# A change to a kernel

A Trainium2 kernel in raw Bass. Each change is traced through the code before it is run; then its result is given, and at the end why.

## The inputs

The reference program's inputs, by name, type and shape:

~~~text
x: float32 [512, 512]
src: int32 [8704]
dst: int32 [8704]
edge_type_4: int32 [8704]
edge_weight: float32 [8704]
L0_gnn_Wqkv: float32 [1536, 512]
L0_gnn_bqkv: float32 [1536]
L0_gnn_Wo: float32 [512, 512]
L0_gnn_bo: float32 [512]
L0_gnn_W1: float32 [512, 512]
L0_gnn_b1: float32 [512]
L0_gnn_g1: float32 [512]
L0_gnn_beta1: float32 [512]
L0_gnn_g2: float32 [512]
L0_gnn_beta2: float32 [512]
L1_gnn_W: float32 [512, 512]
L1_gnn_b: float32 [512]
L2_gnn_self_W: float32 [512, 512]
L2_gnn_self_b: float32 [512]
L2_gnn_rel_W: float32 [4, 512, 512]
L2_gnn_rel_b: float32 [4, 512]
L2_gnn_ln1_w: float32 [512]
L2_gnn_ln1_b: float32 [512]
L2_gnn_W1: float32 [512, 1024]
L2_gnn_b1: float32 [1024]
L2_gnn_W2: float32 [1024, 512]
L2_gnn_b2: float32 [512]
L2_gnn_ln2_w: float32 [512]
L2_gnn_ln2_b: float32 [512]
L3_gnn_Wq: float32 [512, 512]
L3_gnn_Wk: float32 [512, 512]
L3_gnn_Wv: float32 [512, 512]
L3_gnn_Wo: float32 [512, 512]
L3_gnn_ln1_g: float32 [512]
L3_gnn_ln1_b: float32 [512]
L3_gnn_ln2_g: float32 [512]
L3_gnn_ln2_b: float32 [512]
L3_gnn_W1: float32 [512, 256]
L3_gnn_b1: float32 [256]
L3_gnn_W2: float32 [256, 512]
L3_gnn_b2: float32 [512]
~~~

## The kernel

This version passes the check below. Parts that the changes do not touch are left out, as marked.

~~~python
from contextlib import ExitStack
import numpy as np
import concourse.bass as bass
from concourse import mybir
F32, F32R = mybir.dt.float32, mybir.dt.float32r
F16, BF16 = mybir.dt.float16, mybir.dt.bfloat16
I32, U32, U16 = mybir.dt.int32, mybir.dt.uint32, mybir.dt.uint16
ALU = mybir.AluOpType
ACT = mybir.ActivationFunctionType
AX_X = mybir.AxisListType.X
P = 128
N = 512
D = 512
# ... lines 14 to 29 stand in the diff
MASK = 1e9
# ... lines 31 to 37 stand in the diff
           + [("w3_q", K, D), ("w3_k", K, D), ("w3_v", K, D), ("w3_o", K, D), ("w3_1", K, D // 2), ("w3_2", K // 2, D)])
W = {name: n for n, (name, _, _) in enumerate(WEIGHTS)}
QUARTERS = [(n, k) for n, (_, ks, _) in enumerate(WEIGHTS) for k in range(ks)]
def psum_plan():
# ... lines 42 to 47 left out
            use(("score", a, m), m % 3)
            use(("probT", a, m), 3 + m % 3)
        for p in range(HEADS // 2):
            use(("mix", a, p), 6 + p % 2)
# ... lines 52 to 58 stand in the diff
    for s in range(3):
        for b in range(8):
            use(("counts", s, b), b)
    attention(0)
    tiles("o0", 0)
    tiles("turn0", 4)
    tiles("countsT", 0)
# ... lines 66 to 84 left out
    tiles("o3", 0)
    tiles("turn4", 4)
    tiles("hid3", 0, 2)
    tiles("f3", 4)
    return plan
PLAN = psum_plan()
# ... lines 91 to 98 stand in the diff
        def sb(name, shape, dt):
            return ctx.enter_context(nc.sbuf_tensor(name, shape, dt))
        def region(*phases):
            made = {}
            for phase in phases[:-1]:
                with ExitStack() as c:
                    for name, shape, dt in phase:
                        made[name] = c.enter_context(nc.sbuf_tensor(name, shape, dt))
            for name, shape, dt in phases[-1]:
                made[name] = sb(name, shape, dt)
            return made
        def sem(name):
# ... lines 111 to 131 stand in the diff
        std = sb("std", [P, 40], F32)
        rstd = sb("rstd", [P, 40], F32)
        peak = sb("peak", [P, 2 * ITEMS], F32)
        total = sb("total", [P, 2 * ITEMS], F32)
# ... lines 136 to 183 stand in the diff
            eng.wait_ge(full[b], n + 1)
        def wait_freed(eng, name):
            b, n = PLAN[name]
            eng.wait_ge(free[b], n + 1)
        def frees(ins, name):
            ins.then_inc(free[PLAN[name][0]], 1)
            return ins
        def ps(name):
            return bank[PLAN[name][0]]
        def chainer(eng, semaphore):
            count = [0]
            def link(ins):
                count[0] += 1
                ins.then_inc(semaphore, 1)
                eng.wait_ge(semaphore, count[0])
            return link
        block = ctx.enter_context(nc.Block())
        def piece(n, k):
            name, _, width = WEIGHTS[n]
            return weights[name][k * P:(k + 1) * P, :]
# ... lines 204 to 222 stand in the diff
                    eng.wait_ge(s["w_low"], q - 2)
                width = WEIGHTS[n][2]
# ... lines 225 to 237 stand in the diff
                eng.dma_start(out.rearrange("(i p) d -> p i d", p=P)[:, i, :], x[:, i, :]).then_inc(s["stored"], 16)
            eng.wait_ge(s["stored"], 16 * T)
        @block.gpsimd
        def _(pool):
            link = chainer(pool, s["pool_chain"])
            def cast(n):
                name, ks, width = WEIGHTS[n]
                if n >= WSLOTS:
                    before = WEIGHTS[n - WSLOTS][0]
                    if before in W_LAST:
                        wait_full(pool, W_LAST[before])
                    else:
                        pool.wait_ge(s["rel_used"], int(before[-1]) + 1)
# ... lines 251 to 308 stand in the diff
            def residual(L, src, slot, loads, use):
                pool.wait_ge(ld_par[slot], 16 * loads)
                for i in range(T):
                    use(i)
                    pool.tensor_tensor(y[:, i, :], src[:, i, :], par[:, slot, :], ALU.add).then_inc(s["res_ready"], 1)
            residual(1, h, 4, 1, lambda i: pool.wait_ge(s["normed"], i + 1))
            cast(6)
            for i in range(T):
                pool.wait_ge(s["cph_ready"], i + 1)
                pool.tensor_tensor(cpl[:, i, :], call[:, i, :], cph[:, i, :], ALU.subtract).then_inc(s["cpl_ready"], 1)
# ... lines 319 to 340 left out
        def _(pe):
# ... lines 342 to 345 left out
            def finish(mm, name):
                mm.then_inc(full[PLAN[name][0]], 1)
            def product(name, left, right, ks=K, start=True, stop=True):
                for k in range(ks):
# ... lines 350 to 352 left out
                    mm = pe.matmul(ps(name)[:], ah, bh, start=False, stop=stop and k == ks - 1)
                return mm
            def w_ready(n):
                pe.wait_ge(s["w_low"], QUARTERS.index((n, WEIGHTS[n][1] - 1)) + 1)
            def w_tile(n, c=None):
                def get(k):
                    cut = slice(0, WEIGHTS[n][2]) if c is None else slice(c * P, (c + 1) * P)
                    return wh[n % WSLOTS][:, k, cut], wl[n % WSLOTS][:, k, cut]
                return get
            def t_tile(i=None):
                cut = slice(0, N) if i is None else slice(i * P, (i + 1) * P)
                return lambda k: (th[:, k, cut], tl[:, k, cut])
            def chunk(c, total_c, sweep, slot, names, first, last, counted):
# ... lines 366 to 372 stand in the diff
                if not last:
                    mm.then_inc(s[f"hot_used{sweep}"], 1)
            def sweep(w, blocks, before, names):
                for name in names:
                    begin(name)
                for slot in range(RING):
                    chunk(slot, before + slot + 1, w, slot, names, slot == 0, False, True)
                with pe.Fori(1, blocks - 1) as b:
                    for slot in range(RING):
                        chunk(None, b * RING + (before + slot + 1), w, slot, names, False, False, True)
                for slot in range(RING):
                    c = (blocks - 1) * RING + slot
                    chunk(c, before + c + 1, w, slot, names, False, slot == RING - 1, True)
# ... lines 386 to 391 left out
            def rows(name, w, ready, ks=K):
# ... lines 393 to 397 left out
            def turn(t, src, ln):
                for i in range(T):
                    pe.wait_ge(s["normed"], 4 * ln + i + 1)
                    begin((f"turn{t}", i))
                    for f in range(K):
                        mm = pe.transpose(ps((f"turn{t}", i))[:, f * P:(f + 1) * P], src[:, i, f * P:(f + 1) * P], ident[:])
                    finish(mm, (f"turn{t}", i))
            def attention(a, base):
# ... lines 406 to 408 left out
                for m in range(ITEMS + 5):
# ... lines 410 to 415 left out
                    if 2 <= m < ITEMS + 2:
# ... lines 417 to 419 left out
                        for j in range(T):
                            mm = pe.transpose(ps(("probT", a, t))[:, j * P:(j + 1) * P], sp[:, t % 4, j * P:(j + 1) * P], ident[:])
                        finish(mm, ("probT", a, t))
                    t = m - 4
                    if t >= 0 and t % (2 * T) == 2 * T - 1:
# ... lines 425 to 428 left out
                        begin(name)
                        for j in range(T):
                            for e in range(2):
                                hd = 2 * p + e
# ... lines 433 to 446 stand in the diff
            rows("o0", 3, tt(4))
            turn(0, h, 0)
            for i in range(T):
                begin(("countsT", i))
                pe.wait_ge(s["call_ready"], T)
                for j in range(T):
                    mm = pe.transpose(ps(("countsT", i))[:, j * P:(j + 1) * P], call[:, j, i * P:(i + 1) * P], ident[:])
# ... lines 454 to 457 left out
            for f in range(K):
                begin(("z1", f))
                cut = slice(f * P, (f + 1) * P)
# ... lines 461 to 464 left out
            def gathered(r):
                pe.wait_ge(s["countl_ready"], T * (r + 1))
                for f in range(K):
                    begin(("z2", r, f))
                    cut = slice(f * P, (f + 1) * P)
# ... lines 470 to 472 left out
                for k in range(T):
                    pe.matmul(ps(("z2", r, 4))[:], ones[:], countl[:, k, :], start=k == 0, stop=False)
                    mm = pe.matmul(ps(("z2", r, 4))[:], ones[:], counth[:, k, :], start=False, stop=k == T - 1)
                finish(mm, ("z2", r, 4))
            def spread(r):
                w_ready(7 + r)
                pe.wait_ge(s["zh_ready"], K * (r + 1))
                pe.wait_ge(s["zl_ready"], K * (r + 1))
                for i in range(T):
# ... lines 482 to 484 left out
                    cut = slice(i * P, (i + 1) * P)
                    mm = product(name, lambda k: (zh[:, r % 2, k, cut], zl[:, r % 2, k, cut]), w_tile(7 + r), K, start=r == 0, stop=False)
                mm.then_inc(s["rel_used"], 1)
# ... lines 488 to 497 left out
            pe.wait_ge(s["ld_rel"], 64)
# ... lines 499 to 510 left out
            for i in range(T):
                name, cut = ("f2", i), slice(i * P, (i + 1) * P)
# ... lines 513 to 525 left out
            for i in range(T):
                name, cut = ("f3", i), slice(i * P, (i + 1) * P)
# ... lines 528 to 530 left out
        def _(act):
            link = chainer(act, s["act_chain"])
            def load_par(slot, name):
                act.dma_start(par[:, slot, :], rows_of[name].to_broadcast([P, D])).then_inc(ld_par[slot], 16)
            def high(name, dst, semaphore):
                wait_full(act, name)
                act.copy(dst, ps(name)[:]).then_inc(semaphore, 1)
            def turned(t):
                for i in range(T):
                    wait_full(act, (f"turn{t}", i))
                    act.copy(th[:, :, i * P:(i + 1) * P], ps((f"turn{t}", i))[:].rearrange("p (f n) -> p f n", f=K)).then_inc(s["th_ready"], 1)
# ... lines 542 to 546 left out
            def attention(a, base):
                for m in range(ITEMS + 3):
                    if m < ITEMS:
                        act.wait_ge(s["peaked"], base + m + 1)
                        c = base + m
                        act.activation(sp[:, m % 4, :], sp[:, m % 4, :], ACT.Exp, bias=peak[:, c:c + 1], scale=-1.0,
                                       accum_out=total[:, c:c + 1]).then_inc(s["exped"], 1)
                    t = m - 3
                    if t >= 0:
# ... lines 556 to 559 left out
                        frees(act.copy(probT[:, hd % 4, :, i * P:(i + 1) * P],
                                       ps(("probT", a, t))[:].rearrange("p (j n) -> p j n", j=T)), ("probT", a, t))
                        wait_freed(act, ("probT", a, t))
                        act.sem_inc(s["probT_ready"], 1)
                    if m >= 12 and (m - 12) % (2 * T) == 0:
                        mixed(a, (m - 12) // (2 * T))
# ... lines 566 to 590 stand in the diff
                    if c:
                        act.wait_ge(s["unpacked"], 8 * c)
                    frees(act.copy(packed[:, i, :], ps(("counts", c, i))[:]), ("counts", c, i))
                for i in range(T):
                    for pair in range(2):
                        n = 8 * c + 2 * i + pair
                        slot = 2 * (i % 2) + pair
                        wait_freed(act, ("counts", c, 4 * pair + i))
# ... lines 599 to 602 left out
                        act.activation(hi[:, slot, :], hi[:, slot, :], ACT.Identity, bias=const[:, 2:3]).then_inc(s["hi_ready"], 1)
# ... lines 604 to 608 left out
            for i in range(T):
                act.wait_ge(s["log_in"], i + 1)
                act.activation(logc[:, i, :], logc[:, i, :], ACT.Ln).then_inc(s["log_ready"], 1)
# ... lines 612 to 615 left out
            for i in range(T):
                act.copy(cph[:, i, :], call[:, i, :]).then_inc(s["cph_ready"], 1)
            act.wait_ge(s["res_ready"], 8)
# ... lines 619 to 634 left out
            for i in range(T):
                act.wait_ge(s["normed"], 4 * 3 + i + 1)
                act.copy(rowh2[:, i, :], x[:, i, :]).then_inc(s["rowh_ready"], 1)
            def count_high(r):
                if r:
                    wait_full(act, ("z2", r - 1, 4))
                for i in range(T):
                    act.copy(counth[:, i, :], counts[:, r // 2, r % 2, i, :]).then_inc(s["counth_ready"], 1)
            def z_high(r):
# ... lines 644 to 648 left out
                if r == 0:
                    act.wait_ge(s["deg_zero"], 2)
                frees(act.copy(deg_rows[32 * r:32 * r + 1, :], ps(("z2", r, 4))[32 * r:32 * r + 1, :]), ("z2", r, 4))
                wait_freed(act, ("z2", r, 4))
                act.sem_inc(s["degr_ready"], 1)
# ... lines 654 to 673 left out
            act.wait_ge(s["res_ready"], 16)
# ... lines 675 to 682 left out
            for f in range(K):
                wait_freed(act, ("k3", f))
                act.sem_inc(s["k_ready"], 1)
# ... lines 686 to 688 left out
            for f in range(2):
# ... lines 690 to 692 left out
                act.copy(hidh[:, f, :], hidden[:, f, :]).then_inc(s["hidh_ready"], 1)
# ... lines 694 to 696 left out
        def _(dve):
            link = chainer(dve, s["dve_chain"])
            def low(name, dst, highs, count, done):
# ... lines 700 to 702 left out
                dve.sem_inc(done, 1)
            def turned(t, n):
                for i in range(T):
                    cut = slice(i * P, (i + 1) * P)
# ... lines 707 to 716 left out
            def apply(L, i, t, gain=None, shift=None, to=None):
# ... lines 718 to 720 left out
                if gain is None:
                    dve.tensor_scalar(to, t, mv[:, c, 0:1], rstd[:, c:c + 1], ALU.subtract, ALU.mult).then_inc(s["normed"], 1)
# ... lines 723 to 726 left out
            def apply_and_add(L, gain, shift):
                for i in range(T):
                    apply(L, i, y[:, i, :], gain, shift)
                    dve.wait_ge(s["normed"], 4 * L + i + 1)
                    link(dve.tensor_tensor(y[:, i, :], y[:, i, :], x[:, i, :], ALU.add))
# ... lines 732 to 803 stand in the diff
                frees(dve.tensor_tensor(v[:, i, :], ps(("v0", i))[:], par[:, 0, :], ALU.add), ("v0", i))
                wait_freed(dve, ("v0", i))
                dve.sem_inc(s["v_ready"], 1)
            def unpack(c, i, n_ready, tile):
                for pair in range(2):
# ... lines 809 to 812 left out
                    if c:
                        dve.tensor_tensor(pk, pk, lo, ALU.add).then_inc(s["digits_added"], 1)
                        dve.wait_ge(s["digits_added"], n_ready + (pair - 8))
                        dve.scalar_tensor_tensor(out=lo, in0=hi[:, slot, :], scalar=-BASE, in1=pk, op0=ALU.mult, op1=ALU.add)
                        dve.tensor_tensor(up, up, hi[:, slot, :], ALU.add).then_inc(s["unpacked"], 1)
                    else:
                        dve.scalar_tensor_tensor(out=lo, in0=hi[:, slot, :], scalar=-BASE, in1=pk, op0=ALU.mult, op1=ALU.add)
                        dve.tensor_copy(up, hi[:, slot, :]).then_inc(s["unpacked"], 1)
            before = 0
            for c in range(3):
                w = 1 + c
                if c == 0:
# ... lines 825 to 842 stand in the diff
                        dve.wait_ge(s["unpacked"], 8 * c)
                    frees(dve.tensor_copy(packed[:, 4 + i, :], ps(("counts", c, 4 + i))[:]), ("counts", c, 4 + i))
            for i in range(T):
                unpack(2, i, 16 + 2 * i + 1, i)
            def attention(a, base, mask):
                for m in range(ITEMS + 1):
                    if m < ITEMS:
# ... lines 850 to 853 left out
                        if m == 0:
                            dve.wait_ge(s["bias_loaded" if a == 0 else "bias3_ready"], 16 if a == 0 else T)
# ... lines 856 to 858 left out
                        dve.sem_inc(s["peaked"], 1)
                    if m >= 1:
# ... lines 861 to 864 left out
                        if mask is None:
                            ins = dve.tensor_scalar(sp[:, t % 4, :], sp[:, t % 4, :], scale[:, c:c + 1], None, ALU.mult)
                        else:
                            ins = dve.tensor_scalar(sp[:, t % 4, :], sp[:, t % 4, :], scale[:, c:c + 1], mask(t % T), ALU.mult, ALU.mult)
                        ins.then_inc(s["scaled"], 1)
# ... lines 870 to 880 left out
            for i in range(T):
# ... lines 882 to 884 left out
                dve.sem_inc(s["call_ready"], 1)
            for i in range(T):
                dve.wait_ge(s["res_ready"], i + 1)
# ... lines 888 to 895 left out
            for i in range(T):
# ... lines 897 to 899 left out
                dve.sem_inc(s["log_in"], 1)
# ... lines 901 to 904 left out
                dve.sem_inc(s["deg_ready"], 1)
# ... lines 906 to 914 left out
            for i in range(T):
                cut = slice(i * P, (i + 1) * P)
# ... lines 917 to 978 left out
            def hid_low(f, count):
                dve.wait_ge(s["hidh_ready"], count)
                dve.tensor_tensor(hidl[:, f, :], hidden[:, f % 4, :], hidh[:, f, :], ALU.subtract).then_inc(s["hidl_ready"], 1)
            for f in range(8):
                hid_low(f, f + 1)
            for i in range(T):
                dve.wait_ge(s["res_ready"], 12 + i + 1)
# ... lines 986 to 991 left out
            for f in range(K):
# ... lines 993 to 995 left out
                dve.sem_inc(s["q_ready"], 1)
            for i in range(T):
# ... lines 998 to 1000 left out
                dve.sem_inc(s["v_ready"], 1)
# ... lines 1002 to 1012 left out
            for i in range(T):
                dve.wait_ge(s["res_ready"], 16 + i + 1)
# ... lines 1015 to 1019 left out
def kernel(**inputs):
# ... lines 1021 to 1024 left out
    def give(name, a):
        a = np.ascontiguousarray(a)
        arrays[name] = a
        return nc.dram_tensor(name, a.shape, mybir.dt.from_np(a.dtype), kind="ExternalInput").ap()
# ... lines 1029 to 1034 stand in the diff
        weights[f"w0_{part}"] = qkv[:, n * D:(n + 1) * D]
    weights["w0_o"] = give("w0_o", get["L0_gnn_Wo"].T)
    weights["w0_1"] = give("w0_1", get["L0_gnn_W1"].T)
    weights["w1"] = give("w1", get["L1_gnn_W"])
    weights["w2_self"] = give("w2_self", get["L2_gnn_self_W"])
    rel = give("w2_rel", get["L2_gnn_rel_W"])
# ... lines 1041 to 1050 left out
    rows_of = {name: give(name, row(a)) for name, a in {
        "b0_v": get["L0_gnn_bqkv"][2 * D:], "b0_o": get["L0_gnn_bo"], "b0_1": get["L0_gnn_b1"],
        "g0_1": get["L0_gnn_g1"], "c0_1": get["L0_gnn_beta1"], "g0_2": get["L0_gnn_g2"], "c0_2": get["L0_gnn_beta2"],
        "b1": get["L1_gnn_b"], "b2_self": get["L2_gnn_self_b"], "b2_2": get["L2_gnn_b2"],
        "g2_1": get["L2_gnn_ln1_w"], "c2_1": get["L2_gnn_ln1_b"], "g2_2": get["L2_gnn_ln2_w"], "c2_2": get["L2_gnn_ln2_b"],
        "b3_2": get["L3_gnn_b2"], "g3_1": get["L3_gnn_ln1_g"], "c3_1": get["L3_gnn_ln1_b"],
# ... lines 1057 to 1070 stand in the diff
~~~

## The check

Each version is built for the chip and then run in the instruction-level simulator with its race detector on. The run must end, and the outputs must be finite and agree with the reference within bounds. A version can fail by a data race, a semaphore race, a deadlock, NaN or inf, wrong values, a read of memory that it has not written, or a refusal by the build. The simulator fills memory that was never written with NaN and refuses most reads of bytes that still belong to an earlier tile.

## Change 1, to the kernel above

~~~diff
--- before.py
+++ after.py
@@ -14,16 +14,17 @@
 T = N // P
 K = D // P
 E = 8704
-ROW = 70
-ROWS = -(-E // ROW)
-LAST = E - (ROWS - 1) * ROW
+CHUNKS = E // P
+WINDOW = 3
+GROUP = 4
 CELLS = N * N
 HEADS = 8
 HD = D // HEADS
 ITEMS = HEADS * T
-RING = 5
-TBLOCKS = ROW // RING
-CBLOCKS = (4, 5, 5)
+RING = 4
+TBLOCKS = CHUNKS // RING
+CBLOCKS = (5, 6, 6)
+STATIC = 52
 BASE = 4096.0
 MID = 1600.0
 ROUND = 12582912.0
@@ -31,7 +32,8 @@
 OUT_OF_RANGE = float(2 ** 20)
 EPS = 1e-5
 WSLOTS = 3
-assert max(CBLOCKS) * RING * ROWS < 4096 and sum(CBLOCKS) == TBLOCKS
+assert E == CHUNKS * P and max(CBLOCKS) * RING * P < 4096 and sum(CBLOCKS) == TBLOCKS
+assert RING == GROUP and STATIC + (CBLOCKS[0] - 1) * RING == CHUNKS
 WEIGHTS = ([("w0_q", K, D), ("w0_k", K, D), ("w0_v", K, D), ("w0_o", K, D), ("w0_1", K, D), ("w1", K, D), ("w2_self", K, D)]
            + [(f"w2_rel{r}", K, D) for r in range(4)]
            + [("w2_1a", K, D), ("w2_1b", K, D), ("w2_2a", K, D), ("w2_2b", K, D)]
@@ -52,7 +54,6 @@
     def tiles(name, first, n=4):
         for i in range(n):
             use((name, i), first + i % 4)
-    tiles("rows", 0)
     tiles("q0", 4)
     tiles("k0", 0)
     tiles("v0", 4)
@@ -91,8 +92,8 @@
 W_LAST = {"w0_q": ("q0", 3), "w0_k": ("k0", 3), "w0_v": ("v0", 3), "w0_o": ("o0", 3), "w0_1": ("f0", 3), "w1": ("g1", 3),
           "w2_self": ("self2", 3), "w2_1a": ("hid2", 3), "w2_1b": ("hid2", 7), "w2_2a": ("f2", 3), "w2_2b": ("f2", 3),
           "w3_q": ("q3", 3), "w3_k": ("k3", 3), "w3_v": ("v3", 3), "w3_o": ("o3", 3), "w3_1": ("hid3", 1), "w3_2": ("f3", 3)}
-def build(nc, x0, x0t, edges, edge_w, weights, rows_of, cols_of, rel_b, ident_d, iota_d, later_d, power_d, out):
-    sums_dram = nc.dram_tensor("row_sums", (CELLS, 1), F32, kind="Internal").ap()
+def build(nc, x0, x0t, edges, edge_rows, edge_w, weights, rows_of, cols_of, rel_b, ident_d, iota_d, later_d, out):
+    keys_dram = nc.dram_tensor("edge_keys", (1, E), F32, kind="Internal").ap()
     bias_dram = nc.dram_tensor("edge_bias", (CELLS, 1), F32, kind="Internal").ap()
     by_tile = lambda d: d.rearrange("(i p n) o -> p i (n o)", i=T, p=P)
     with ExitStack() as ctx:
@@ -111,21 +112,17 @@
             return ctx.enter_context(nc.semaphore(name))
         bank = [ctx.enter_context(nc.psum_tensor(f"bank{b}", [P, 512], F32)) for b in range(8)]
         ident = sb("ident", [P, P], F32)
-        iota = sb("iota", [P, N], F16)
+        iota = sb("iota", [P, 2 * N], F16)
         const = sb("const", [P, 4], F32)
-        power = sb("power", [P, 2], F32)
-        ei = sb("ei", [P, 3, ROW], I32)
-        ef = sb("ef", [P, 3, ROW], F32)
-        ew = sb("ew", [P, ROW], F32)
-        key = sb("key", [P, ROW], F32)
-        keyt = sb("keyt", [P, ROW], F32)
-        own = sb("own", [P, ROW], F32)
-        own_power = sb("own_power", [P, ROW], F32)
-        digit = sb("digit", [P, 2, ROW], F32)
-        pack = sb("pack", [P, 2, ROW], F32)
-        cell_at = sb("cell_at", [P, ROW], U32)
-        got = sb("got", [P, ROW], F32)
-        spare = sb("spare", [P, 2, ROW], F32)
+        ef = sb("ef", [P, 3, CHUNKS], F32)
+        ew = sb("ew", [P, CHUNKS], F32)
+        ewn = sb("ewn", [P, CHUNKS], F32)
+        key = sb("key", [P, CHUNKS], F32)
+        dup = sb("dup", [P, CHUNKS], F32)
+        high_pair = sb("high_pair", [P, CHUNKS], F32)
+        pair_dst = sb("pair_dst", [P, CHUNKS], F32)
+        digit = sb("digit", [P, CHUNKS], F32)
+        cell_at = sb("cell_at", [P, CHUNKS], U32)
         cols = sb("cols", [P, 18], F32)
         stats = sb("stats", [P, 8, 6], F32)
         mv = sb("mv", [P, 40, 2], F32)
@@ -136,48 +133,50 @@
         scale = sb("scale", [P, 2 * ITEMS], F32)
         deg = sb("deg", [P, 6, T], F32)
         ones = sb("ones", [P, P], F32R)
-        rel_rows = sb("rel_rows", [P, D], F32)
-        deg_rows = sb("deg_rows", [P, N], F32)
         wh = [sb(f"wh{s}", [P, K, D], F32R) for s in range(WSLOTS)]
         wl = [sb(f"wl{s}", [P, K, D], F32R) for s in range(WSLOTS)]
         wraw = sb("wraw", [P, 3, D], F32)
-        counts = sb("counts", [P, 2, 2, T, N], U16)
         nbias = sb("nbias", [P, T, N], F32)
-        x = sb("x", [P, T, D], F32)
-        h = sb("h", [P, T, D], F32)
+        xh = region([("keyb", [P, E + (WINDOW - 1) * P], F32)],
+                    [("counts", [P, 2, 2, T, N], U16), ("x", [P, T, D], F32), ("h", [P, T, D], F32),
+                     ("rel_rows", [P, D], F32), ("deg_rows", [P, N], F32)])
+        keyb, counts, x, h, rel_rows, deg_rows = (xh[k] for k in ("keyb", "counts", "x", "h", "rel_rows", "deg_rows"))
         y = sb("y", [P, T, D], F32)
         th = sb("th", [P, K, N], F32R)
         tl = sb("tl", [P, K, N], F32R)
         par = sb("par", [P, 6, D], F32)
-        ab = region([("same", [P, ROW, ROW], F16), ("later", [P, ROW, ROW], F16)],
+        ab = region([("ei", [P, 3, CHUNKS], I32), ("er", [CHUNKS, 2, P], I32), ("row_key", [CHUNKS, P], F32)],
                     [("rowh1", [P, T, D], F32R), ("rowl1", [P, T, D], F32R)],
                     [("rowh2", [P, T, D], F32R), ("rowl2", [P, T, D], F32R), ("counth", [P, T, N], F32R), ("countl", [P, T, N], F32R)],
                     [("gap", [P, 24 * 256], F32), ("hidden", [P, 4, N], F32)],
-                    [("gap0", [P, 24 * 256], F32), ("sums", [P, T, N], F32)],
                     [("gap1", [P, 24 * 256], F32), ("hi", [P, 4, N], F32)],
                     [("gap2", [P, 24 * 256], F32), ("logc", [P, T, N], F32)],
                     [("qT", [P, K, N], F32), ("kT", [P, K, N], F32), ("v", [P, T, D], F32), ("sp", [P, 4, N], F32)])
-        cc = region([("hot", [P, RING, 3, N], BF16), ("packed", [P, 8, N], F32)],
+        cc = region([("hot", [P, RING, 3, N], BF16), ("packed", [P, 8, N], F32), ("later", [P, WINDOW * P], F16), ("eq", [P, GROUP, WINDOW * P], F16)],
                     [("call", [P, T, N], F32), ("cph", [P, T, N], F32R), ("cpl", [P, T, N], F32R)],
                     [("hidh", [P, 8, N], F32R), ("hidl", [P, 8, N], F32R)],
                     [("zh", [P, 2, K, N], F32R), ("zl", [P, 2, K, N], F32R)],
                     [("probT", [P, 4, T, N], F32)])
-        same, later, sums, hi, logc, hidden = (ab[k] for k in ("same", "later", "sums", "hi", "logc", "hidden"))
+        hi, logc, hidden = (ab[k] for k in ("hi", "logc", "hidden"))
         qT, kT, v, sp = (ab[k] for k in ("qT", "kT", "v", "sp"))
         rowh1, rowl1, rowh2, rowl2, counth, countl = (ab[k] for k in ("rowh1", "rowl1", "rowh2", "rowl2", "counth", "countl"))
         hot, packed, call, cph, cpl = (cc[k] for k in ("hot", "packed", "call", "cph", "cpl"))
+        later, eq = cc["later"], cc["eq"]
+        ei, er, row_key = ab["ei"], ab["er"], ab["row_key"]
         zh, zl, hidh, hidl, probT = (cc[k] for k in ("zh", "zl", "hidh", "hidl", "probT"))
         full = [sem(f"full{b}") for b in range(8)]
         free = [sem(f"free{b}") for b in range(8)]
         s = {n: sem(n) for n in (
-            "ld_edge", "ld_const", "ld_xt", "ld_x", "ld_w0", "ld_w1", "ld_w2", "cast0", "cast1", "w_low", "ld_rel", "ld_cols",
-            "dve_chain", "act_chain", "pool_chain", "edge_pad", "w_pad", "keys", "edges_float", "own_done",
-            "hot_ready", "hot_used0", "hot_used1", "hot_used2", "hot_used3",
-            "x_high", "x_low", "res_ready", "sums_out", "sums_stored", "gathered", "picked", "bias_init", "bias_cleared", "scattered", "bias_loaded",
+            "ld_edge", "ld_rows", "ld_ew", "ld_iota", "ld_later", "ld_ident", "ld_xt", "ld_x", "ld_w0", "ld_w1", "ld_w2", "cast0", "cast1", "w_low", "ld_rel", "ld_cols",
+            "dve_chain", "act_chain", "pool_chain", "row_keys", "keys_stored", "tail_keys", "placed", "dups_done", "w_high",
+            "hot_ready", "hot_used1", "hot_used2", "hot_used3",
+            "x_high", "x_low", "res_ready", "bias_init", "bias_cleared", "bias_loaded",
             "hi_ready", "unpacked", "digits_added", "q_ready", "k_ready", "v_ready", "peaked", "exped", "scaled", "probT_ready",
             "th_ready", "tl_ready", "var", "dev", "normed", "const_ready", "call_ready", "log_in", "log_ready", "deg_ready", "root", "dinv",
             "bias3_ready", "cph_ready", "cpl_ready", "rowh_ready", "rowl_ready", "counth_ready", "countl_ready",
             "zh_ready", "zl_ready", "rel_used", "hid_ready", "hidh_ready", "hidl_ready", "degr_ready", "deg_zero", "call_loops", "stored")}
+        ld_keys = [sem(f"ld_keys{k}") for k in range(4)]
+        scattered = [sem(f"scattered{k}") for k in range(WINDOW)]
         ld_par = [sem(f"ld_par{k}") for k in range(6)]
         def wait_full(eng, name):
             b, n = PLAN[name]
@@ -204,19 +203,9 @@
         @block.sync
         def _(sp_):
             eng = sp_
-            eng.wait_ge(s["edge_pad"], 1)
-            for a in range(3):
-                eng.dma_start(ei[0:ROWS - 1, a, :], edges[a, 0:(ROWS - 1) * ROW].rearrange("(p j) -> p j", j=ROW)).then_inc(s["ld_edge"], 16)
-                eng.dma_start(ei[ROWS - 1:ROWS, a, 0:LAST], edges[a, (ROWS - 1) * ROW:E].rearrange("(p j) -> p j", p=1)).then_inc(s["ld_edge"], 16)
-            eng.dma_start(iota[:], iota_d.to_broadcast([P, N])).then_inc(s["ld_const"], 16)
-            eng.dma_start(power[:], power_d).then_inc(s["ld_const"], 16)
-            eng.dma_start(later[:].rearrange("p a b -> p (a b)"), later_d.to_broadcast([P, ROW * ROW])).then_inc(s["ld_const"], 16)
-            eng.dma_start(ident[:], ident_d).then_inc(s["ld_const"], 16)
-            eng.wait_ge(s["w_pad"], 1)
-            eng.dma_start(ew[0:ROWS - 1, :], edge_w[0:(ROWS - 1) * ROW].rearrange("(p j) -> p j", j=ROW)).then_inc(s["ld_edge"], 16)
-            eng.dma_start(ew[ROWS - 1:ROWS, 0:LAST], edge_w[(ROWS - 1) * ROW:E].rearrange("(p j) -> p j", p=1)).then_inc(s["ld_edge"], 16)
+            eng.dma_start(er[:], edge_rows.rearrange("a c p -> c a p")).then_inc(s["ld_rows"], 16)
+            eng.dma_start(ei[:], edges.rearrange("a p c -> p a c")).then_inc(s["ld_edge"], 16)
             eng.dma_start(y[:], x0t.rearrange("(k p) n -> p k n", p=P)).then_inc(s["ld_xt"], 16)
-            eng.dma_start(cols[:], cols_of).then_inc(s["ld_cols"], 16)
             def raw(q):
                 n, k = QUARTERS[q]
                 if q >= 3:
@@ -225,13 +214,21 @@
                 eng.dma_start(wraw[:, q % 3, 0:width], piece(n, k)).then_inc(s[f"ld_w{q % 3}"], 16)
             for q in range(3):
                 raw(q)
-            eng.dma_start(x[:], x0.rearrange("(i p) d -> p i d", p=P)).then_inc(s["ld_x"], 16)
+            eng.dma_start(later[:], later_d).then_inc(s["ld_later"], 16)
+            eng.dma_start(ew[:], edge_w).then_inc(s["ld_ew"], 16)
+            eng.dma_start(cols[:], cols_of).then_inc(s["ld_cols"], 16)
+            eng.dma_start(iota[:], iota_d.to_broadcast([P, 2 * N])).then_inc(s["ld_iota"], 16)
+            for q in range(3, 12):
+                raw(q)
+            eng.dma_start(ident[:], ident_d).then_inc(s["ld_ident"], 16)
             for slot, name in ((0, "b0_v"), (1, "b0_o"), (2, "g0_1"), (3, "c0_1"), (4, "b0_1"), (5, "g0_2")):
                 eng.dma_start(par[:, slot, :], rows_of[name].to_broadcast([P, D])).then_inc(ld_par[slot], 16)
+            eng.wait_ge(s["dups_done"], 1)
+            eng.dma_start(x[:], x0.rearrange("(i p) d -> p i d", p=P)).then_inc(s["ld_x"], 16)
             eng.wait_ge(s["deg_zero"], 1)
             for r in range(4):
                 eng.dma_start(rel_rows[32 * r:32 * r + 1, :], rel_b[r:r + 1, :]).then_inc(s["ld_rel"], 16)
-            for q in range(3, len(QUARTERS)):
+            for q in range(12, len(QUARTERS)):
                 raw(q)
             for i in range(T):
                 eng.wait_ge(s["normed"], 4 * 9 + i + 1)
@@ -251,58 +248,41 @@
                 pool.dma_start(wh[n % WSLOTS][:, 0:ks, 0:width], weights[name].rearrange("(k p) d -> p k d", p=P)).then_inc(s[f"cast{n % 2}"], 16)
             def low(n):
                 _, ks, width = WEIGHTS[n]
-                pool.wait_ge(s[f"cast{n % 2}"], 16 * (n // 2 + 1))
+                if n >= 3:
+                    pool.wait_ge(s[f"cast{n % 2}"], 16 * (n // 2 - (0 if n % 2 else 1)))
                 for k in range(ks):
                     q = QUARTERS.index((n, k))
                     pool.wait_ge(s[f"ld_w{q % 3}"], 16 * (q // 3 + 1))
+                    if n < 3:
+                        pool.wait_ge(s["w_high"], q + 1)
                     pool.tensor_tensor(wl[n % WSLOTS][:, k, 0:width], wraw[:, q % 3, 0:width], wh[n % WSLOTS][:, k, 0:width],
                                        ALU.subtract).then_inc(s["w_low"], 1)
-            cast(0)
-            cast(1)
             pool.memset(nbias[:], MASK).then_inc(s["bias_init"], 1)
             pool.wait_ge(s["bias_init"], 1)
             for i in range(T):
                 link(pool.affine_select(out=nbias[:, i, :], in_=nbias[:, i, :], pattern=[[-1, N]], compare_op=ALU.not_equal,
                                         fill=0.0, base=P * i, channel_multiplier=1))
             pool.dma_start(by_tile(bias_dram), nbias[:]).then_inc(s["bias_cleared"], 16)
-            for k in range(K):
-                pool.wait_ge(s["x_high"], k + 1)
-                pool.tensor_tensor(tl[:, k, :], y[:, k, :], th[:, k, :], ALU.subtract).then_inc(s["x_low"], 1)
             low(0)
-            cast(2)
             low(1)
             low(2)
+            pool.wait_ge(s["bias_cleared"], 16)
+            for c in range(CHUNKS):
+                if c % GROUP == 0:
+                    pool.wait_ge(s["placed"], c // GROUP + 1)
+                if c >= WINDOW:
+                    pool.wait_ge(scattered[c % WINDOW], 16 * (c // WINDOW))
+                pool.indirect_dma_start(out=bias_dram, out_offset=bass.IndirectOffsetOnAxis(ap=cell_at[:, c:c + 1], axis=0),
+                                        in_=ewn[:, c:c + 1], in_offset=None,
+                                        bounds_check=CELLS - 1, oob_is_err=False).then_inc(scattered[c % WINDOW], 16)
+            for k in range(WINDOW):
+                pool.wait_ge(scattered[k], 16 * len(range(k, CHUNKS, WINDOW)))
+            pool.dma_start(nbias[:], by_tile(bias_dram)).then_inc(s["bias_loaded"], 16)
             pool.wait_ge(s["ld_x"], 16)
             pool.wait_ge(ld_par[1], 16)
             pool.wait_ge(s["x_low"], K)
             for i in range(T):
                 pool.tensor_tensor(y[:, i, :], x[:, i, :], par[:, 1, :], ALU.add).then_inc(s["res_ready"], 1)
-            pool.wait_ge(s["sums_out"], T)
-            pool.dma_start(by_tile(sums_dram), sums[:]).then_inc(s["sums_stored"], 16)
-            pool.wait_ge(s["keys"], 1)
-            pool.wait_ge(s["sums_stored"], 16)
-            for j in range(ROW):
-                pool.indirect_dma_start(out=got[0:ROWS, j:j + 1], out_offset=None, in_=sums_dram,
-                                        in_offset=bass.IndirectOffsetOnAxis(ap=cell_at[0:ROWS, j:j + 1], axis=0),
-                                        bounds_check=CELLS - 1, oob_is_err=False).then_inc(s["gathered"], 16)
-            pool.wait_ge(s["gathered"], 16 * ROW)
-            pool.wait_ge(s["own_done"], 1)
-            r_ = slice(0, ROWS)
-            link(pool.tensor_scalar(spare[r_, 0, :], got[r_], power[r_, 1:2], None, ALU.is_lt))
-            link(pool.tensor_tensor(spare[r_, 0, :], spare[r_, 0, :], own[r_], ALU.mult))
-            link(pool.tensor_scalar(spare[r_, 0, :], spare[r_, 0, :], -OUT_OF_RANGE, OUT_OF_RANGE, ALU.mult, ALU.add))
-            link(pool.tensor_scalar(spare[r_, 1, :], key[r_], 0.0, 2 * OUT_OF_RANGE, ALU.is_lt, ALU.mult))
-            link(pool.tensor_tensor(spare[r_, 0, :], spare[r_, 0, :], spare[r_, 1, :], ALU.add))
-            link(pool.tensor_tensor(spare[r_, 0, :], spare[r_, 0, :], key[r_], ALU.add))
-            link(pool.tensor_copy(cell_at[r_], spare[r_, 0, :]))
-            link(pool.tensor_scalar(ew[r_], ew[r_], -1.0, None, ALU.mult))
-            pool.wait_ge(s["bias_cleared"], 16)
-            for j in range(ROW):
-                pool.indirect_dma_start(out=bias_dram, out_offset=bass.IndirectOffsetOnAxis(ap=cell_at[0:ROWS, j:j + 1], axis=0),
-                                        in_=ew[0:ROWS, j:j + 1], in_offset=None,
-                                        bounds_check=CELLS - 1, oob_is_err=False).then_inc(s["scattered"], 16)
-            pool.wait_ge(s["scattered"], 16 * ROW)
-            pool.dma_start(nbias[:], by_tile(bias_dram)).then_inc(s["bias_loaded"], 16)
             for n in (3, 4, 5):
                 cast(n)
                 low(n)
@@ -366,7 +346,7 @@
                 pe.wait_ge(s["hot_ready"], total_c)
                 for n, name in enumerate(names):
                     i, kind = n % T, n // T
-                    mm = pe.matmul(ps(name)[:], hot[0:ROWS, slot, 0, i * P:(i + 1) * P], hot[0:ROWS, slot, 1 + kind, :],
+                    mm = pe.matmul(ps(name)[:], hot[:, slot, 0, i * P:(i + 1) * P], hot[:, slot, 1 + kind, :],
                                    start=first, stop=last, skip_group_check=True)
                     if last:
                         finish(mm, name)
@@ -433,14 +413,14 @@
                                 mm = pe.matmul(ps(name)[HD * e:HD * e + HD, :], v[:, j, hd * HD:(hd + 1) * HD],
                                                probT[:, hd % 4, j, :], start=j == 0, stop=j == T - 1, skip_group_check=True)
                         finish(mm, name)
-            sweep(0, TBLOCKS, 0, [("rows", i) for i in range(T)])
             columns("q0", 0, lambda i: pe.wait_ge(s["x_low"], K))
             columns("k0", 1, lambda i: None)
             rows("v0", 2, lambda i: None)
-            before = TBLOCKS * RING
+            before = 0
             for c in range(3):
                 sweep(1 + c, CBLOCKS[c], before, [("counts", c, b) for b in range(8)])
                 before += CBLOCKS[c] * RING
+            pe.wait_ge(s["ld_ident"], 16)
             attention(0, 0)
             tt = lambda n: (lambda i: (pe.wait_ge(s["th_ready"], n), pe.wait_ge(s["tl_ready"], n)))
             tti = lambda n: (lambda i: (pe.wait_ge(s["th_ready"], n + i + 1), pe.wait_ge(s["tl_ready"], n + i + 1)))
@@ -566,25 +546,27 @@
                 mixed(a, HEADS // 2 - 1)
             def mixed(a, p):
                 high(("mix", a, p), th[:, p, :], s["th_ready"])
+            act.wait_ge(s["row_keys"], 1)
+            act.dma_start(keys_dram.rearrange("o (c p) -> (o c) p", p=P), row_key[:]).then_inc(s["keys_stored"], 16)
             act.wait_ge(s["ld_xt"], 16)
             for k in range(K):
                 act.copy(th[:, k, :], y[:, k, :]).then_inc(s["x_high"], 1)
+            act.wait_ge(s["keys_stored"], 16)
+            for k in range(4):
+                cut = slice(k * E // 4, (k + 1) * E // 4)
+                act.dma_start(keyb[:, cut], keys_dram[:, cut].to_broadcast([P, E // 4])).then_inc(ld_keys[k], 16)
+            for q in range(12):
+                n, k = QUARTERS[q]
+                act.wait_ge(s[f"ld_w{q % 3}"], 16 * (q // 3 + 1))
+                act.copy(wh[n][:, k, :], wraw[:, q % 3, :]).then_inc(s["w_high"], 1)
             act.wait_ge(s["const_ready"], 1)
-            for i in (0, 1):
-                wait_full(act, ("rows", i))
-                frees(act.copy(sums[:, i, :], ps(("rows", i))[:]), ("rows", i))
-            for i in (0, 1):
-                wait_freed(act, ("rows", i))
-                act.sem_inc(s["sums_out"], 1)
             act.wait_ge(s["ld_cols"], 16)
-            act.wait_ge(s["own_done"], 1)
             for f in range(K):
                 wait_full(act, ("k0", f))
                 frees(act.activation(kT[:, f, :], ps(("k0", f))[:], ACT.Identity, bias=cols[:, 4 + f:5 + f]), ("k0", f))
             for f in range(K):
                 wait_freed(act, ("k0", f))
                 act.sem_inc(s["k_ready"], 1)
-            act.wait_ge(s["sums_stored"], 16)
             for c in range(3):
                 for i in range(T):
                     wait_full(act, ("counts", c, i))
@@ -732,72 +714,70 @@
                     moments(L + 1, i, y[:, i, :])
                 for i in range(T):
                     apply(L + 1, i, y[:, i, :], to=x[:, i, :])
-            link(dve.memset(ei[:], -1))
-            dve.sem_inc(s["edge_pad"], 1)
-            link(dve.memset(ew[:], 0.0))
-            dve.sem_inc(s["w_pad"], 1)
             for n, value in enumerate((EPS, ROUND, -ROUND, -MID / BASE)):
                 link(dve.memset(const[:, n:n + 1], value))
             dve.sem_inc(s["const_ready"], 1)
-            link(dve.memset(rel_rows[:], 0.0))
-            dve.sem_inc(s["deg_zero"], 1)
-            link(dve.memset(deg_rows[:], 0.0))
-            dve.sem_inc(s["deg_zero"], 1)
             link(dve.memset(ones[:].bitcast(F32), 1.0))
-            r_ = slice(0, ROWS)
-            dve.wait_ge(s["ld_edge"], 128)
-            dve.wait_ge(s["ld_const"], 64)
+            link(dve.memset(keyb[:, E:], -1.0))
+            dve.wait_ge(s["ld_rows"], 16)
+            dve.scalar_tensor_tensor(out=row_key[:], in0=er[:, 1, :], scalar=float(N), in1=er[:, 0, :], op0=ALU.mult, op1=ALU.add)\
+                .then_inc(s["row_keys"], 1)
+            dve.wait_ge(s["ld_edge"], 16)
             link(dve.tensor_copy(ef[:], ei[:]))
             src, dst, typ = ef[:, 0, :], ef[:, 1, :], ef[:, 2, :]
             link(dve.scalar_tensor_tensor(out=key[:], in0=dst, scalar=float(N), in1=src, op0=ALU.mult, op1=ALU.add))
-            link(dve.scalar_tensor_tensor(out=keyt[:], in0=src, scalar=float(N), in1=dst, op0=ALU.mult, op1=ALU.add))
-            link(dve.tensor_scalar(cell_at[:], keyt[:], 0.0, None, ALU.max))
-            dve.sem_inc(s["keys"], 1)
-            link(dve.tensor_tensor(same[:], key[:].unsqueeze(2).to_broadcast([P, ROW, ROW]),
-                                   key[:].unsqueeze(1).to_broadcast([P, ROW, ROW]), ALU.is_equal))
-            link(dve.tensor_tensor(same[:], same[:], later[:], ALU.mult))
-            link(dve.tensor_reduce(own[:], same[:], AX_X, ALU.max))
-            link(dve.tensor_scalar(own[:], own[:], -1.0, 1.0, ALU.mult, ALU.add))
-            dve.sem_inc(s["own_done"], 1)
-            link(dve.tensor_scalar(own_power[:], own[:], power[:, 0:1], None, ALU.mult))
-            def build_chunk(j, slot, kinds):
-                dve.tensor_scalar(hot[r_, slot, 0, :], iota[r_, :], ef[r_, 0, bass.ts(j, 1)], None, ALU.is_equal)
-                for n, weight in enumerate(kinds):
-                    ins = dve.tensor_scalar(hot[r_, slot, 1 + n, :], iota[r_, :], ef[r_, 1, bass.ts(j, 1)], weight(j), ALU.is_equal, ALU.mult)
-                ins.then_inc(s["hot_ready"], 1)
-            last_row = [lambda j: own_power[r_, bass.ts(j, 1)]]
-            by_type = [lambda j, n=n: pack[r_, n, bass.ts(j, 1)] for n in range(2)]
-            for slot in range(RING):
-                build_chunk(slot, slot, last_row)
-            with dve.Fori(1, TBLOCKS) as b:
+            link(dve.tensor_scalar(high_pair[:], typ, 2.0, None, ALU.is_ge))
+            link(dve.scalar_tensor_tensor(out=pair_dst[:], in0=high_pair[:], scalar=float(N), in1=dst, op0=ALU.mult, op1=ALU.add))
+            link(dve.scalar_tensor_tensor(out=digit[:], in0=high_pair[:], scalar=-2.0, in1=typ, op0=ALU.mult, op1=ALU.add))
+            link(dve.tensor_scalar(digit[:], digit[:], BASE - 1.0, 1.0, ALU.mult, ALU.add))
+            for k in range(K):
+                dve.wait_ge(s["x_high"], k + 1)
+                dve.tensor_tensor(tl[:, k, :], y[:, k, :], th[:, k, :], ALU.subtract).then_inc(s["x_low"], 1)
+            dve.wait_ge(s["ld_ew"], 16)
+            link(dve.tensor_scalar(ewn[:], ew[:], -1.0, None, ALU.mult))
+            dve.wait_ge(s["ld_later"], 16)
+            def later_same(c, k):
+                return dve.scalar_tensor_tensor(out=eq[:, k, :], in0=keyb[:, bass.ds(c * P, WINDOW * P)], scalar=key[:, bass.ds(c, 1)],
+                                                in1=later[:], op0=ALU.is_equal, op1=ALU.mult, accum_out=dup[:, bass.ds(c, 1)])
+            def place(c):
+                for k in range(GROUP):
+                    ins = later_same(c + k, k)
+                link(ins)
+                dve.scalar_tensor_tensor(out=cell_at[:, bass.ds(c, GROUP)], in0=dup[:, bass.ds(c, GROUP)], scalar=OUT_OF_RANGE,
+                                         in1=key[:, bass.ds(c, GROUP)], op0=ALU.mult, op1=ALU.add).then_inc(s["placed"], 1)
+            def place_some(first, last):
+                for c in range(first, last, GROUP):
+                    need = min((c + GROUP + WINDOW - 1) * P - 1, E - 1) // (E // 4)
+                    had = min((c + WINDOW - 1) * P - 1, E - 1) // (E // 4) if c else -1
+                    for piece in range(had + 1, need + 1):
+                        dve.wait_ge(ld_keys[piece], 16)
+                    place(c)
+            def build_chunk(j, slot):
+                dve.tensor_scalar(hot[:, slot, 0, :], iota[:, 0:N], ef[:, 0, bass.ds(j, 1)], None, ALU.is_equal)
+                dve.tensor_scalar(hot[:, slot, 1:3, :].rearrange("p a n -> p (a n)"), iota[:], pair_dst[:, bass.ds(j, 1)],
+                                  digit[:, bass.ds(j, 1)], ALU.is_equal, ALU.mult).then_inc(s["hot_ready"], 1)
+            def first_block(sweep, names, blocks, before):
+                n = blocks[sweep - 1] * RING if sweep else 0
                 for slot in range(RING):
-                    dve.wait_ge(s["hot_used0"], b * RING + (slot - RING + 1))
-                    build_chunk(b * RING + slot, slot, last_row)
-            for n in range(2):
-                for d in range(2):
-                    link(dve.tensor_scalar(digit[:, d, :], typ, float(2 * n + d), BASE if d else 1.0, ALU.is_equal, ALU.mult))
-                link(dve.tensor_tensor(pack[:, n, :], digit[:, 0, :], digit[:, 1, :], ALU.add))
-            def first_block(sweep, names, blocks, before):
-                n = blocks[sweep - 1] * RING
-                for slot in range(RING):
-                    if slot < RING - 1:
-                        dve.wait_ge(s[f"hot_used{sweep - 1}"], n - RING + slot + 1)
+                    if sweep == 0:
+                        pass
+                    elif slot < RING - 1:
+                        dve.wait_ge(s[f"hot_used{sweep}"], n - RING + slot + 1)
                     else:
                         wait_full(dve, names[-1])
-                    build_chunk(before + slot, slot, by_type)
-            blocks = (TBLOCKS,) + CBLOCKS
-            first_block(1, [("rows", T - 1)], blocks, 0)
-            for i in (2, 3):
-                wait_full(dve, ("rows", i))
-                frees(dve.tensor_copy(sums[:, i, :], ps(("rows", i))[:]), ("rows", i))
-                wait_freed(dve, ("rows", i))
-                dve.sem_inc(s["sums_out"], 1)
+                    build_chunk(before + slot, slot)
+            place_some(0, 16)
             for f in range(K):
                 wait_full(dve, ("q0", f))
-                dve.wait_ge(s["ld_cols"], 16)
+                if f == 0:
+                    dve.wait_ge(s["ld_cols"], 16)
                 frees(dve.tensor_scalar(qT[:, f, :], ps(("q0", f))[:], cols[:, f:f + 1], -HD ** -0.5, ALU.add, ALU.mult), ("q0", f))
                 wait_freed(dve, ("q0", f))
                 dve.sem_inc(s["q_ready"], 1)
+            place_some(16, 36)
+            dve.wait_ge(s["ld_iota"], 16)
+            first_block(0, None, CBLOCKS, 0)
+            place_some(36, STATIC)
             dve.wait_ge(ld_par[0], 16)
             for i in range(T):
                 wait_full(dve, ("v0", i))
@@ -825,18 +805,28 @@
                     with dve.Fori(1, CBLOCKS[0]) as b:
                         for slot in range(RING):
                             dve.wait_ge(s["hot_used1"], b * RING + (slot - RING + 1))
-                            build_chunk(b * RING + slot, slot, by_type)
+                            build_chunk(b * RING + slot, slot)
+                        place(b * RING + (STATIC - RING))
+                    dve.sem_inc(s["dups_done"], 1)
+                    link(dve.memset(rel_rows[:], 0.0))
+                    dve.sem_inc(s["deg_zero"], 1)
+                    link(dve.memset(deg_rows[:], 0.0))
+                    dve.sem_inc(s["deg_zero"], 1)
                 else:
                     with dve.Fori(0, 2) as g:
                         for odd in range(2):
                             for slot in range(RING):
                                 at = (1 + odd) * RING + slot
                                 dve.wait_ge(s[f"hot_used{w}"], g * (2 * RING) + (at - RING + 1))
-                                build_chunk(g * (2 * RING) + (before + at), slot, by_type)
+                                build_chunk(g * (2 * RING) + (before + at), slot)
                             unpack(c - 1, odd, g * 4 + (8 * (c - 1) + 2 * odd + 1), g * 2 + odd)
+                    for slot in range(RING):
+                        at = 5 * RING + slot
+                        dve.wait_ge(s[f"hot_used{w}"], at - RING + 1)
+                        build_chunk(before + at, slot)
                 before += CBLOCKS[c] * RING
                 if c < 2:
-                    first_block(w + 1, [("counts", c, 7)], blocks, before)
+                    first_block(c + 1, [("counts", c, 7)], CBLOCKS, before)
                 for i in range(T):
                     wait_full(dve, ("counts", c, 4 + i))
                     if c:
@@ -1029,6 +1019,7 @@
     get = {name: np.asarray(a) for name, a in inputs.items()}
     column = lambda a: a.reshape(-1, P).T
     row = lambda a: a.reshape(1, D)
+    by_chunk = lambda a: a.reshape(CHUNKS, P).T
     weights = {}
     qkv = give("w0_qkv", get["L0_gnn_Wqkv"].T)
     for n, part in enumerate("qkv"):
@@ -1057,14 +1048,11 @@
         "g3_2": get["L3_gnn_ln2_g"], "c3_2": get["L3_gnn_ln2_b"]}.items()}
     cols_of = give("cols_in", np.concatenate([column(get["L0_gnn_bqkv"][:2 * D]), column(get["L2_gnn_b1"]), column(get["L3_gnn_b1"])], axis=1))
     ident_d = give("ident_in", np.eye(P, dtype=np.float32))
-    iota_d = give("iota_in", np.arange(N, dtype=np.float16)[None])
-    later_d = give("later_in", np.triu(np.ones((ROW, ROW), np.float16), 1).reshape(1, -1))
-    power = np.ones((P, 2), np.float32)
-    power[:ROWS, 0] = [4.0 ** (p - 62) for p in range(ROWS)]
-    power[:ROWS, 1] = [2 * 4.0 ** (p - 62) for p in range(ROWS)]
-    power_d = give("power_in", power)
+    iota_d = give("iota_in", np.arange(2 * N, dtype=np.float16)[None])
+    later_d = give("later_in", np.triu(np.ones((P, WINDOW * P), np.float16), 1))
     out = nc.dram_tensor("result", (N, D), F32, kind="ExternalOutput").ap()
     build(nc, give("x0", get["x"]), give("x0t", get["x"].T),
-          give("edges_in", np.stack([get["src"], get["dst"], get["edge_type_4"]])), give("edge_w", get["edge_weight"]),
-          weights, rows_of, cols_of, give("rel_b", get["L2_gnn_rel_b"]), ident_d, iota_d, later_d, power_d, out)
+          give("edges_in", np.stack([by_chunk(get[name]) for name in ("src", "dst", "edge_type_4")])),
+          give("edge_rows", np.stack([get[name].reshape(CHUNKS, P) for name in ("src", "dst")])), give("edge_w", by_chunk(get["edge_weight"])),
+          weights, rows_of, cols_of, give("rel_b", get["L2_gnn_rel_b"]), ident_d, iota_d, later_d, out)
     return run_bass_kernel_spmd(nc, [arrays], core_ids=[0]).results[0]["result"]
~~~

### Trace

1. Hunks in order.
- Constants: 68 chunks of 128 edges, `RING = 4`, `CBLOCKS = (5, 6, 6)`, `STATIC = 52`. The "rows" PSUM tiles go.
- Buffers: `keyb` shares a region with `counts`, `x`, `h`, `rel_rows`, `deg_rows`. `ei`, `er`, `row_key` lie under `qT`. `later`, `eq` follow `packed`.
- Semaphores: `row_keys`, `keys_stored`, `placed`, `dups_done`, `w_high`, `ld_keys`, `scattered` and the split loads are new.
- Sync queue: loads are reordered, and `x` waits for `dups_done`.
- Pool: casts 0 to 2 and the gather go; 68 scatters wait on `placed`.
- PE: sweep 0 goes; `ld_ident` is awaited.
- ScalarE: stores and broadcasts the keys, and makes `wh` for 12 quarters.
- VectorE: `later_same`, `place`, `place_some`, new `build_chunk`, `first_block`, a `place` inside the first runtime loop, then the `rel_rows` and `deg_rows` memsets.
- Host: chunked inputs, 1024-entry iota, a 128 by 384 mask.

2. Constants. 68 * 128 = 8704. 5 + 6 + 6 = 17 = 68 / 4. 6 * 4 * 128 = 3072 < 4096. 52 + 4 * 4 = 68. Both asserts hold. Digits are `(typ - 2*high) * 4095 + 1`, so 1 or 4096, exact in bf16. The iota reaches 1023, exact in fp16.

3. Region sizes. `keyb` takes 8960 * 4 = 35840 B; the last phase takes 16384 + 8192 + 8192 + 2048 + 2048 = 36864 B. The `cc` first phase is 12288 + 16384 + 768 + 3072 = 32512 B, under the 32768 B of `probT`. `ei`, `er`, `row_key` are 816 + 1024 + 512 = 2352 B, inside the range of `qT`.

4. Can the first `qT` write hit a live `row_key`? The store increments `keys_stored`; ScalarE waits for 16 before issuing the `ld_keys` loads. VectorE's `place_some(0, 16)` waits for `ld_keys[0]` before any `qT` write. The reads of `er` and `ei` are earlier VectorE work, and `ei` is linked. Ordered.

5. Key pieces. Each is 2176 keys. For c = 0 the last key is (0+4+2)*128-1 = 767, piece 0. For c = 12 it is 2303, so piece 1 is awaited. For c = 48 it is 6911, piece 3, already awaited by then (6528 begins it). The last trip, c = 64, reads through (67+3)*128 = 8960, the end of `keyb`, whose tail holds -1.0. In bounds and written.

6. Does the scatter keep the last duplicate? Chunk c waits `scattered[c % 3] >= 16*(c//3)`, so chunk c-3 has landed. The mask removes an edge with a later equal key in chunks c to c+2. A duplicate sum of any count times 2^20 stays out of range. One semaphore serves one transfer in flight. Correct.

7. Casts. `low(3)` waits `cast1 >= 16`, `low(4)` waits `cast0 >= 16`, `low(5)` waits `cast1 >= 32`, and n = 6 waits `cast0 >= 32`. These match the issued casts now that 0, 1, 2 are gone. For q < 12 `w_high >= q + 1` orders ScalarE's copy before the subtract, and `w_low >= q - 2` orders the reuse of `wraw`.

8. Ring. In sweep 1 the loop has b = 1 to 4 with wait `4b + slot - 3`: 1 at the first, 16 at b = 4, slot 3. `first_block(1, ...)` has n = 20 and waits 17, 18, 19, then the last tile; the PE increments 19 times. Sweep 2 loops over at = 4 to 19, then 20 to 23 with waits 17 to 20, and PE gives 23. These counts agree.

9. Deadlock around `dups_done`? The VectorE loop needs `hot_used1`, which needs q0, k0, v0 on PE. Those need `w_low` up to 12, which Pool gives before its first wait on `placed`. Sync reaches `ld_cols`, `ld_iota` and `par` loads before waiting for `dups_done`. No cycle is visible.

10. `place` inside the loop. The code is `link(ins)` after four `later_same`, then `cell_at` computed from `dup`. `chainer` does `count[0] += 1`, `ins.then_inc(semaphore, 1)`, `eng.wait_ge(semaphore, count[0])`. `count` is a Python number, fixed when the body is traced. Before the `Fori` this is exact. The body of `with dve.Fori(1, CBLOCKS[0]) as b` is traced once and runs four times; other waits there carry `b` in their threshold. Call the link's number C.
- Trip b = 1: the semaphore stands at C-1, the increment makes it C, and the wait is real.
- Trip b = 2: it already stands at C. `wait_ge(C)` passes before the increment of the fourth `later_same` arrives.
- Trips b = 3 and 4: it stands at C+1 and C+2. The wait passes at once.

11. Does something else order the read? The instruction after the wait reads `dup[:, ds(c, 4)]`, written as `accum_out` by the four preceding instructions, the last directly before it. VectorE is a FIFO, but the Trainium skill's VectorE page says the drain does not make a same-engine read after write safe, and that AWS's compiler treats one as needing a semaphore. The loop's `hot_used1` waits precede `later_same`, so they do not help. From b = 2 onward, chunk 56 on, nothing orders the accumulator write with the `cell_at` read.

12. Consequences after the loop. The chain semaphore is 3 ahead. `dve.sem_inc(s["dups_done"], 1)` need not follow completion of the `keyb` reads, so the `x` load may overwrite `keyb` under them. `link(dve.memset(rel_rows[:], 0.0))` waits for C+1 with C+3 present, so `deg_zero` can be raised while the memset is in flight and the `rel_rows` loads race with it. Later links are loose as well.

13. Is it the semaphore or the data that fails? All chain increments come from one engine in queue order, so the fault is a missing order between a write and a read, met at the second loop trip. That is a data race on `dup`.

14. Weighing. Sizes, ring counts, key windows and scatter order close. The frozen link threshold inside the runtime loop does not: it is certain on every schedule from b = 2, ahead of the `keyb`/`x` and `rel_rows` overlaps. The forecast is a data race report, with a semaphore report as the lesser possibility.

Verdict before the run: it fails with a data race (chance of passing: 7 in 100).

### Result

The version failed with a data race.

~~~text
RaceCondition: Single-core race (core 0)
READ(dup) without proper synchronization with prior op WRITE(dup) which is DVE instruction #121, but this READ is only synchronized with DVE instructions through #111.
Prior Instruction I-4611 : DVE TensorScalarPtr out=[dt.float16@eq_set:[[1536, 128], [1, 384]], dt.float32@dup_set:R[DVE_tmp_4609][[68, 128], [1, 1]]] in=[dt.float32@keyb_set:R[DVE_tmp_4616][[8960, 128], [1, 384]], dt.float32@key_set:R[DVE_tmp_4618][[68, 128], [1, 1]], dt.float16@later_set:[[384, 128], [1, 384]]] op0=AluOpType.is_equal reverse0=False op1=AluOpType.mult reverse1=False apply_transpose=False is_tensor_scalar_addr=False is_scalar_tensor_tensor=True is_tensor_tensor_scan=False negate_second_output=False 
Current Instruction I-4668 : DVE TensorScalarPtr out=[dt.uint32@cell_at_set:R[DVE_tmp_4666][[68, 128], [1, 4]]] in=[dt.float32@dup_set:R[DVE_tmp_4609][[68, 128], [1, 4]], 1048576, dt.float32@key_set:R[DVE_tmp_4618][[68, 128], [1, 4]]] op0=AluOpType.mult reverse0=False op1=AluOpType.add reverse1=False apply_transpose=False is_tensor_scalar_addr=False is_scalar_tensor_tensor=True is_tensor_tensor_scan=False negate_second_output=False  update:S[placed]++1
~~~

## Trying a fix

Steps 10 and 11 found it: instruction #121 is the `later_same` writing `dup`, I-4668 reads `dup` for `cell_at`, and the frozen link covers only #111. The threshold must advance with `c`; a semaphore of its own also keeps `dve_chain` exact after the loop.

~~~diff
--- before.py
+++ after.py
@@ -169,5 +169,5 @@
         s = {n: sem(n) for n in (
             "ld_edge", "ld_rows", "ld_ew", "ld_iota", "ld_later", "ld_ident", "ld_xt", "ld_x", "ld_w0", "ld_w1", "ld_w2", "cast0", "cast1", "w_low", "ld_rel", "ld_cols",
-            "dve_chain", "act_chain", "pool_chain", "row_keys", "keys_stored", "tail_keys", "placed", "dups_done", "w_high",
+            "dve_chain", "act_chain", "pool_chain", "row_keys", "keys_stored", "tail_keys", "dup_ready", "placed", "dups_done", "w_high",
             "hot_ready", "hot_used1", "hot_used2", "hot_used3",
             "x_high", "x_low", "res_ready", "bias_init", "bias_cleared", "bias_loaded",
@@ -742,6 +742,6 @@
             def place(c):
                 for k in range(GROUP):
-                    ins = later_same(c + k, k)
-                link(ins)
+                    later_same(c + k, k).then_inc(s["dup_ready"], 1)
+                dve.wait_ge(s["dup_ready"], c + GROUP)
                 dve.scalar_tensor_tensor(out=cell_at[:, bass.ds(c, GROUP)], in0=dup[:, bass.ds(c, GROUP)], scalar=OUT_OF_RANGE,
                                          in1=key[:, bass.ds(c, GROUP)], op0=ALU.mult, op1=ALU.add).then_inc(s["placed"], 1)
~~~

Every `later_same` adds one, so after the group at `c` the count is exactly `c + GROUP`: 52 after the static part, then 56 to 68 in the loop. The `keyb` reads are then complete before `dups_done`, and later links are exact again. One more semaphore and one more runtime expression are small risks. A fault elsewhere in this large change, hidden by the early stop, is the larger one. Chance of passing: 80 in 100.

The patched version passed the check.

The run confirms that a threshold moving with `c` removes the report and that no other fault shows in the simulator; the patched version was not run on a chip. The patch cures the fault: each group now waits for its own four increments, in every trip. It gives up no part of the change and only the overlap that was the race. The looser links after the loop, exact again by the code, were not tested alone.

## Why change 1 failed

The rule is that a repeated wait orders its own trip only if its threshold counts that trip's increment. That follows from `chainer`. The Trainium skill's VectorE page adds that the drain does not make a same-engine read after write safe. Before the change, the printed link calls of this duplicate search stood in straight-line code, where the Python count was exact. The message names the first `later_same` of the trip, whose `eq` output is slot 0. The fourth stands directly before the read, so a chip is exposed too (not run).

The trace in hindsight. The first forecast, a data race on `dup`, was right. Steps 10 and 11 decided it, and both hold.

Step 5 is false in "already awaited by then". At c = 44 the need is 6399 // 2176 = 2, so piece 3 is first awaited at c = 48 itself, just before `place(48)`. Its conclusion stands.

Step 12 is false where it lets the `x` load overwrite `keyb` under the loop's reads, and step 14 repeats that overlap. With the buffers of the region laid out in their printed order, `x` takes bytes 16384 to 24575, which are elements 4096 to 6143 of `keyb`. The loop reads from element 52 * 128 = 6656 on, and the exact links of the static part cover the earlier reads.

The `rel_rows` race of step 12 follows from the code but was not reported. The patched version does not have it, since `dve_chain` is no longer incremented in the loop.

To carry over. When a helper that counts semaphore waits in a Python variable is called from a body moved into a runtime loop, compute its threshold for the second trip. On a semaphore that only counts up, it must grow with the loop variable, or the wait is already met.
